# A change to a kernel

A Trainium2 kernel in Tile for eight cores. Each change is traced through the code before it is run; then its result is given, and at the end why.

## The inputs

From the reference program:

~~~python
kernel_name = 'mk_rec_standalone_d1_rec_r8_d2d4fa'
_drawn_inputs = setup_float32
def setup_float32(seed: int=0):
    np.random.seed(seed)
    _w = jnp.asarray
    def _rec_inputs():
        import jax
        import jax.numpy as jnp
        _rk = jax.random.key(0)
        r_x = -0.000292821 + 1.00034 * jax.random.normal(jax.random.fold_in(_rk, 1), (512, 64, 64), jnp.float32)
        return r_x
    r_x = _rec_inputs()
    def _L0_rec_setup():
        import jax, jax.numpy as jnp
        import numpy as np
        B, F, D = (1024, 64, 64)
        key = jax.random.key(0)
        ks = jax.random.split(key, 7)
        return {'x': jax.random.normal(ks[0], (B, F, D), dtype=jnp.float32), 'W1': jax.random.normal(ks[1], (F, F * F), dtype=jnp.float32) * 0.02, 'b1': jax.random.normal(ks[2], (F,), dtype=jnp.float32) * 0.02, 'W2': jax.random.normal(ks[3], (F, F * F), dtype=jnp.float32) * 0.02, 'b2': jax.random.normal(ks[4], (F,), dtype=jnp.float32) * 0.02, 'Wfc': jax.random.normal(ks[5], (1, 2 * F), dtype=jnp.float32) * 0.02, 'bfc': jax.random.normal(ks[6], (1,), dtype=jnp.float32) * 0.02}
    _L0_rec_all = _L0_rec_setup()
    _L0_rec_in = {k: v for k, v in _L0_rec_all.items() if k in ('W1', 'b1', 'W2', 'b2', 'Wfc', 'bfc')}
    del _L0_rec_all
    return {'r_x': r_x, 'L0_rec_W1': _L0_rec_in['W1'], 'L0_rec_b1': _L0_rec_in['b1'], 'L0_rec_W2': _L0_rec_in['W2'], 'L0_rec_b2': _L0_rec_in['b2'], 'L0_rec_Wfc': _L0_rec_in['Wfc'], 'L0_rec_bfc': _L0_rec_in['bfc']}
def setup_float32(seed=0):
    import zlib
    import numpy as np
    out = dict(_drawn_inputs(seed))
    spreads = {}
    factors = {'L0_rec_b2': 4.598}
    for name, (base, spread) in spreads.items():
        noise = np.random.default_rng([zlib.crc32(name.encode()), seed]).standard_normal(out[name].shape)
        drawn = base * np.exp(spread * noise) if base else spread * noise
        out[name] = jnp.asarray(drawn.astype(out[name].dtype))
    for name, factor in factors.items():
        out[name] = (out[name] * factor).astype(out[name].dtype)
    return out
def setup_inputs():
    return {k: jnp.asarray(v).astype(jnp.bfloat16) for k, v in setup_float32(0).items()}
~~~

## The kernel

This version passes the check below.

~~~python
import contextlib
import ml_dtypes
import numpy as np
import concourse.bass as bass
import concourse.tile as tile
from concourse import mybir
BF = mybir.dt.bfloat16
F32 = mybir.dt.float32
AF = mybir.ActivationFunctionType
ALU = mybir.AluOpType
ET = mybir.EngineType
CHUNKS = ([(k // 2, 128 * k, 128) for k in range(4)] + [(k, 256 * k, 256) for k in range(2, 7)]
          + [(7, 1792, 128), (7, 1920, 128)])
NCH = len(CHUNKS)
C4 = 1024
DIRECT0 = 2
POOL_TILES = (2, 2, 2, 2)
BATCH_A = ((0, 1), (2, 3))
BATCH_C = ((1, 2), (3, 0))
BATCH_D = ((0, 2), (1, 3))
def input_shard_spec():
    return {"r_x": (("core_a", "core_b", "hbm"), None, None)}
def off_rows(c, cp, a2):
    return [(16 * c + 8 * a2 + r, 16 * cp + q) for q in range(16) for r in range(8)]
def within_rows(grp, part):
    o = 32 * grp
    if part == 0:
        return [(o + 16 * c + u, o + 16 * c + 8 + v) for c in range(2) for u in range(8) for v in range(8)]
    rows = [(o + 16 * c + 8 * h + u, o + 16 * c + 8 * h + 4 + v)
            for h in range(2) for c in range(2) for u in range(4) for v in range(4)]
    rows += [(o + 16 * c + 4 * m + u, o + 16 * c + 4 * m + 2 + v)
             for u in range(2) for c in range(2) for m in range(4) for v in range(2)]
    rows += [(o + 2 * m, o + 2 * m + 1) for m in range(16)]
    return rows + [None] * 16
def tiles():
    ts = [off_rows(*BATCH_A[g], a2) for g in range(2) for a2 in range(2)]
    ts += [within_rows(g, p) for g in range(2) for p in range(2)]
    ts += [off_rows(*BATCH_C[g], a2) for g in range(2) for a2 in range(2)]
    ts += [off_rows(*BATCH_D[g], a2) for g in range(2) for a2 in range(2)]
    return ts
def constants():
    ts = tiles()
    sel4 = np.zeros((4, 32, 4, 128), np.float32)
    sel2 = np.zeros((2, 64, 8, 128), np.float32)
    selt = np.zeros((128, 16, 64), np.float32)
    for t, rows in enumerate(ts):
        for m, pr in enumerate(rows):
            for i in pr or ():
                selt[m, t, i] = -1.0
                if t >= 8:
                    sel2[:, i, t - 8, m] = 1.0
                else:
                    grp, kind = (t // 2) % 2, 2 * (t // 4) + t % 2
                    sel4[grp::2, i - 32 * grp, kind, m] = 1.0
    bf = ml_dtypes.bfloat16
    ident = np.concatenate([np.eye(64), np.eye(64)], 0)
    return (sel4.reshape(128, 4, 128).astype(bf), sel2.reshape(128, 8, 128).astype(bf),
            selt.astype(bf), ident.astype(bf))
def kernel(tc, ins, outs):
    nc = tc.nc
    x, W1, b1, W2, b2, Wfc, bfc = (ins[k] for k in (
        "r_x", "L0_rec_W1", "L0_rec_b1", "L0_rec_W2", "L0_rec_b2", "L0_rec_Wfc", "L0_rec_bfc"))
    out = outs[0]
    sel4_d, sel2_d, selt_d, id_d = (
        nc.inline_tensor(v, name=n) for v, n in zip(constants(), ("sel4_c", "sel2_c", "selt_c", "id_c")))
    with contextlib.ExitStack() as es:
        cp = es.enter_context(tc.sbuf_pool(name="const", bufs=1))
        xp = es.enter_context(tc.sbuf_pool(name="xp", bufs=4))
        hp = es.enter_context(tc.sbuf_pool(name="hp", bufs=3))
        zp = es.enter_context(tc.sbuf_pool(name="zp", bufs=4))
        zsp = es.enter_context(tc.sbuf_pool(name="zsp", bufs=8))
        dp = es.enter_context(tc.tile_pool(name="dp", bufs=1, space=bass.MemoryType.DRAM))
        accp = es.enter_context(tc.psum_pool(name="accp", bufs=1))
        sqp = es.enter_context(tc.psum_pool(name="sqp", bufs=3))
        es.enter_context(tc.manual_schedule(engines={ET.PE, ET.Activation, ET.DVE, ET.Pool, ET.SP}))
        xs = cp.tile([128, 2048], BF, name="xs")
        xs2 = cp.tile([128, 2048 - C4], BF, name="xs2")
        xh = cp.tile([128, 2, 2, 2048], BF, name="xh")
        sel4 = cp.tile([128, 4, 128], BF, name="sel4")
        sel2 = cp.tile([128, 8, 128], BF, name="sel2")
        selt = cp.tile([128, 16, 64], BF, name="selt")
        ident = cp.tile([128, 64], BF, name="ident")
        wn = cp.tile([128, 4096], BF, name="wn")
        wp1 = cp.tile([64, 16, 128], BF, name="wp1")
        wdg = cp.tile([64, 64], BF, name="wdg")
        wp2 = cp.tile([128, 4096], BF, name="wp2")
        w1t = cp.tile([128, 16, 64], BF, name="w1t")
        w1d = cp.tile([128, 4, 64], BF, name="w1d")
        w2t = cp.tile([128, 32, 64], BF, name="w2t")
        wsq = cp.tile([128, 2, 2, 64], BF, name="wsq")
        bias = cp.tile([128, 2], BF, name="bias")
        wf = cp.tile([64, 1], BF, name="wf")
        wf2 = cp.tile([128, 1], BF, name="wf2")
        wfp = cp.tile([64, 15], BF, name="wfp")
        wfp2 = cp.tile([128, 2, 15], BF, name="wfp2")
        bfct = cp.tile([8, 1], BF, name="bfct")
        y = cp.tile([8, 8], F32, name="y")
        mine = cp.tile([8, 8], BF, name="mine")
        every = cp.tile([8, 8, 8], BF, name="every")
        h1 = [cp.tile([64, 2 * n], BF, name=f"h1_{k}") for k, (_, _, n) in enumerate(CHUNKS)]
        h2 = [cp.tile([128, n], BF, name=f"h2_{k}") for k, (_, _, n) in enumerate(CHUNKS)]
        scr = [dp.tile([8, 8, 2, n], BF, name=f"scr{k}") for k, (_, _, n) in enumerate(CHUNKS)]
        xv = x[:, :, :].rearrange("(g b) i d -> g i b d", g=2)
        def load_xs(eng, c0, n):
            for g in range(2):
                eng.dma_start(xs[64 * g:64 * g + 64, c0:c0 + n].rearrange("i (b d) -> i b d", d=64),
                              xv[g, :, c0 // 64:(c0 + n) // 64, :])
        def store_scr(k):
            _, c0, n = CHUNKS[k]
            for g in range(2):
                nc.sync.dma_start(scr[k][:, :, g, :].rearrange("r a n -> a r n"), xs[64 * g:64 * g + 64, c0:c0 + n])
        X = [None] * NCH
        H = [None] * NCH
        def load_x(k):
            n = CHUNKS[k][2]
            X[k] = xp.tile([128, 8, 2 * n], BF, name="X")
            src = scr[k][:, :, :, :].rearrange("r a g n -> r (a g n)").unsqueeze(0).to_broadcast([16, 8, 16 * n])
            nc.sync.dma_start(X[k][:].rearrange("p a n -> p (a n)"), src)
        def load_xh(c0, c1, eng=nc.sync):
            n = c1 - c0
            for b in range(2):
                for g in range(2):
                    p0 = 64 * g + 16 * (b + 2)
                    eng.dma_start(xh[:, b, g, c0:c0 + n], xs[p0:p0 + 16, c0:c0 + n].unsqueeze(1).to_broadcast([16, 8, n]))
        def twice(ap):
            return ap.unsqueeze(0).to_broadcast([2] + list(ap.shape))
        def load_xs2(c0, n):
            for g in range(2):
                for d, s, m in ((0, 16, 48), (48, 0, 16)):
                    nc.sync.dma_start(xs2[64 * g + d:64 * g + d + m, c0:c0 + n],
                                      xs[64 * g + s:64 * g + s + m, C4 + c0:C4 + c0 + n])
        nc.sync.dma_start(wn[0:64, :], W1[:, :])
        load_xs(nc.sync, 0, 256)
        nc.sync.dma_start(wn[64:128, :], W2[:, :])
        load_xs(nc.sync, 256, 256)
        for k in range(2):
            store_scr(k)
        load_x(0)
        for k in range(2, 4):
            store_scr(k)
        nc.gpsimd.dma_start(sel4[:], sel4_d[:, :, :])
        nc.gpsimd.dma_start(ident[:], id_d[:, :])
        nc.gpsimd.dma_start(sel2[:], sel2_d[:, :, :])
        nc.gpsimd.dma_start(selt[:], selt_d[:, :, :])
        nc.gpsimd.dma_start(bias[:, 0:1], twice(b1[:].unsqueeze(1)))
        nc.vector.memset(wp1[:, 4:8, :], 0.0)
        nc.vector.memset(wsq[:], 0.0)
        nc.vector.memset(wfp[:], 0.0)
        nc.vector.memset(wfp2[:], 0.0)
        def flat(base, dims):
            ap = wn[0:64, 0:1]
            return bass.AP(tensor=ap.tensor, offset=ap.offset + base, ap=[list(ap.ap[0])] + [[s, n] for s, n in dims])
        def padd(eng, t, lo, i0, j0, di, dj, shape):
            n = int(np.prod(shape))
            o_ = wp1[:, t:, :].rearrange("o t m -> o (t m)")[:, lo:lo + n]
            nm = "abc"[:len(shape)]
            o_ = o_.rearrange(f"o ({' '.join(nm)}) -> o {' '.join(nm)}", **dict(zip(nm, shape)))
            d1 = [(64 * i + j, s) for i, j, s in zip(di, dj, shape)]
            d2 = [(64 * j + i, s) for i, j, s in zip(di, dj, shape)]
            eng.tensor_tensor(o_, flat(64 * i0 + j0, d1), flat(64 * j0 + i0, d2), op=ALU.add)
        def sym_off(eng, t0, pairs):
            for n_, (c, cp_) in enumerate(pairs):
                padd(eng, t0 + 2 * n_, 0, 16 * c, 16 * cp_, (8, 0, 1), (0, 1, 0), (2, 16, 8))
        def sym_within(eng, g):
            o = 32 * g
            padd(eng, 4 + 2 * g, 0, o, o + 8, (16, 1, 0), (16, 0, 1), (2, 8, 8))
            for h in range(2):
                padd(eng, 5 + 2 * g, 32 * h, o + 8 * h, o + 8 * h + 4, (16, 1, 0), (16, 0, 1), (2, 4, 4))
            for u in range(2):
                padd(eng, 5 + 2 * g, 64 + 16 * u, o + u, o + 2, (16, 4, 0), (16, 4, 1), (2, 4, 2))
            padd(eng, 5 + 2 * g, 96, o, o + 1, (2,), (2,), (16,))
        W1P = []
        def prep_w1(half):
            if not half:
                W1P.append(accp.tile([128, 16, 64], BF, name="acc2"))
            ps = W1P[0]
            for t in range(8 * half, 8 * half + 8):
                nc.tensor.transpose(ps[:, t, :], wp1[:, t, :], ident[0:64, :])
            nc.vector.tensor_scalar(w1t[:, 8 * half:8 * half + 8, :], ps[:, 8 * half:8 * half + 8, :], 0.5, None, op0=ALU.mult)
        def prep_wsq():
            ps = accp.tile([128, 512], F32, name="acc2")
            cps = [[ps[64 * g:64 * g + 64, 64 * v:64 * v + 64] for g in range(2)] for v in range(2)]
            for g in range(2):
                nc.tensor.matmul(cps[1][g], lhsT=wdg[:], rhs=ident[0:64, :], start=True, stop=False)
            for t in range(16):
                for g in range(2):
                    nc.tensor.matmul(cps[1][g], lhsT=selt[:, t, :], rhs=w1t[:, t, :], start=False, stop=(t == 15))
            for t in range(12, 16):
                for g in range(2):
                    nc.tensor.matmul(cps[0][g], lhsT=selt[:, t, :], rhs=w1t[:, t, :], start=(t == 12), stop=(t == 15))
            for g in range(2):
                nc.vector.tensor_copy(wsq[64 * g:64 * g + 64, 1, g, :], cps[1][g])
            return cps
        def prep_wsq0(cps):
            for g in range(2):
                nc.vector.tensor_tensor(wsq[64 * g:64 * g + 64, 0, g, :], wsq[64 * g:64 * g + 64, 1, g, :], cps[0][g],
                                        op=ALU.subtract)
            nc.vector.tensor_scalar(w1d[:], w1t[:, 12:16, :], 2.0, None, op0=ALU.mult)
        def prep_w2_perm(eng, b):
            v2 = wn[64:128, :].rearrange("o (a r b q) -> o a b q r", r=8, a=8, q=16, b=4)
            eng.tensor_copy(
                wp2[64:128, 1024 * b:1024 * b + 1024].rearrange("o (a q r) -> o a q r", a=8, q=16), v2[:, :, b])
        def prep_w2_t(half):
            ps = accp.tile([128, 16, 64], BF, name="acc2")
            for n_ in range(16):
                tt = 16 * half + n_
                nc.tensor.transpose(ps[:, n_, :], wp2[64:128, tt * 128:(tt + 1) * 128], ident[64:128, :])
            nc.vector.tensor_copy(w2t[:, 16 * half:16 * half + 16, :], ps[:])
        acc1 = [None] * NCH
        acc2 = [None] * NCH
        PS, ZS, XQ, ZD, Z = {}, {}, {}, {}, {}
        def adds(k, bt):
            _, c0, n = CHUNKS[k]
            PS[k, bt] = [sqp.tile([128, 2, 512], F32, name="sq") for _ in range(2)]
            for t2 in range(2):
                if bt < 2 or (bt == 2 and c0 >= C4):
                    src = xs[:, c0:c0 + n] if bt < 2 else xs2[:, c0 - C4:c0 - C4 + n]
                    for g in range(2):
                        for grp in range(2):
                            p0 = 64 * g + 32 * grp
                            nc.tensor.matmul(PS[k, bt][g][:, grp, t2 * n:(t2 + 1) * n],
                                             lhsT=sel4[p0:p0 + 32, 2 * (bt % 2) + t2, :], rhs=src[p0:p0 + 32, :],
                                             start=True, stop=True, tile_position=(p0, 0))
                else:
                    for grp in range(2):
                        for g in range(2):
                            nc.tensor.matmul(PS[k, bt][g][:, grp, t2 * n:(t2 + 1) * n],
                                             lhsT=sel2[64 * g:64 * g + 64, 4 * (bt - 2) + 2 * grp + t2, :],
                                             rhs=xs[64 * g:64 * g + 64, c0:c0 + n], start=True, stop=True)
        def squares(k, bt):
            n = CHUNKS[k][2]
            ZS[k, bt] = [zsp.tile([128, 2, 2 * n], BF, name="zs") for _ in range(2)]
            for g in range(2):
                nc.scalar.activation(ZS[k, bt][g][:], PS[k, bt][g][:, :, 0:2 * n], AF.Square)
        def contr1(k, bt):
            n = CHUNKS[k][2]
            if bt == 0:
                acc1[k] = accp.tile([128, 512], F32, name="acc1")
            for grp in range(2):
                for t2 in range(2):
                    for g in range(2):
                        nc.tensor.matmul(acc1[k][64 * g:64 * g + 64, 0:n], lhsT=w1t[:, 4 * bt + 2 * grp + t2, :],
                                         rhs=ZS[k, bt][g][:, grp, t2 * n:(t2 + 1) * n],
                                         start=(bt == 0 and grp == 0 and t2 == 0),
                                         stop=(bt == 3 and grp == 1 and t2 == 1))
        def xsquare(k):
            _, c0, n = CHUNKS[k]
            XQ[k] = zsp.tile([128, n], BF, name="xq", bufs=3)
            nc.vector.tensor_tensor(XQ[k][:], xs[:, c0:c0 + n], xs[:, c0:c0 + n], op=ALU.mult)
        def contr_sq(k):
            n = CHUNKS[k][2]
            v = 0 if k >= DIRECT0 else 1
            for g in range(2):
                nc.tensor.matmul(acc1[k][64 * g:64 * g + 64, 0:n], lhsT=wsq[:, v, g, :], rhs=XQ[k][:],
                                 start=False, stop=False)
        def direct(k):
            _, c0, n = CHUNKS[k]
            ZD[k] = zsp.tile([128, 4, 2, n], BF, name="zdir", bufs=2)
            for grp, (c, cp_) in enumerate(BATCH_D):
                nc.vector.tensor_tensor(
                    ZD[k][:, 2 * grp:2 * grp + 2], X[k][:, 2 * c:2 * c + 2].rearrange("p a (g n) -> p a g n", g=2),
                    xh[:, cp_ - 2, :, c0:c0 + n].unsqueeze(1).to_broadcast([128, 2, 2, n]), op=ALU.mult)
        def contr_dir(k):
            n = CHUNKS[k][2]
            for t in range(4):
                for g in range(2):
                    nc.tensor.matmul(acc1[k][64 * g:64 * g + 64, 0:n], lhsT=w1d[:, t, :], rhs=ZD[k][:, t, g, :],
                                     start=False, stop=(t == 3))
        def evac(l, k):
            n = CHUNKS[k][2]
            if l == 0:
                for g in range(2):
                    nc.scalar.activation(h1[k][:, g * n:(g + 1) * n], acc1[k][64 * g:64 * g + 64, 0:n], AF.Relu,
                                         bias=bias[64 * g:64 * g + 64, 0:1])
            else:
                nc.scalar.activation(h2[k][:], acc2[k][:, 0:n], AF.Relu, bias=bias[:, 1:2])
        def load_h(k):
            n = CHUNKS[k][2]
            H[k] = hp.tile([128, 4, 2 * n], BF, name="H")
            for b in range(4):
                nc.sync.dma_start(H[k][:, b, :], h1[k][16 * b:16 * b + 16, :].unsqueeze(1).to_broadcast([16, 8, 2 * n]))
        def products(k, b):
            n = CHUNKS[k][2]
            npl = POOL_TILES[b]
            nd = 8 - npl
            zd = zp.tile([128, 8, 2 * n], BF, name="zd")
            zg = zp.tile([128, 2, 2 * n], BF, name="zg")
            Z[k, b] = (zd, zg)
            h = H[k][:, b, :].unsqueeze(1)
            nc.gpsimd.tensor_tensor(zg[:, 0:npl], X[k][:, nd:8], h.to_broadcast([128, npl, 2 * n]), op=ALU.mult)
            nc.vector.tensor_tensor(zd[:, 0:nd], X[k][:, 0:nd], h.to_broadcast([128, nd, 2 * n]), op=ALU.mult)
        def contr2(k, b):
            n = CHUNKS[k][2]
            nd = 8 - POOL_TILES[b]
            if b == 0:
                acc2[k] = accp.tile([128, 512], F32, name="acc2")
            for a in range(8):
                z = Z[k, b][0][:, a] if a < nd else Z[k, b][1][:, a - nd]
                for g in range(2):
                    nc.tensor.matmul(acc2[k][64 * g:64 * g + 64, 0:n], lhsT=w2t[:, b * 8 + a, :],
                                     rhs=z[:, g * n:(g + 1) * n], start=(b == 0 and a == 0), stop=(b == 3 and a == 7))
        def finish1(k):
            evac(0, k)
            load_h(k)
            if k == 0:
                load_x(1)
            if k + 2 < NCH:
                load_x(k + 2)
            if k == 1:
                load_xs(nc.sync, 512, 512)
            if k == 2:
                load_xs(nc.sync, 1024, 1024)
            if 1 <= k and k + 3 < NCH:
                store_scr(k + 3)
            if k == 3:
                load_xs2(0, 1024)
            if k in (2, 4, 6):
                load_xh(256 * k, 256 * k + 512)
        def l1_item(k, s):
            if s < 3 or k < DIRECT0:
                adds(k, s)
                squares(k, s)
                if s == 0:
                    xsquare(k)
            else:
                direct(k)
        def l1_contr(k, s):
            if s < 3 or k < DIRECT0:
                if s == 3:
                    contr_sq(k)
                contr1(k, s)
            else:
                contr_sq(k)
                contr_dir(k)
            if s == 3:
                finish1(k)
        POOLED = {}
        def pool_rows(l, k, first=False, last=False):
            if first:
                POOLED[0] = sqp.tile([128, 2, 512], F32, name="sq")
            row, c0, n = CHUNKS[k]
            o = POOLED[0][0:8, 0, :].rearrange("p (g n) -> p g n", g=2)[:, :, c0 % 256:c0 % 256 + n]
            if l == 0:
                nc.tensor.matmul(o, lhsT=wfp[:, 7 - row:15 - row], rhs=h1[k][:].rearrange("p (g n) -> p g n", g=2),
                                 start=first, stop=last)
            else:
                for g in range(2):
                    nc.tensor.matmul(o[:, g, :], lhsT=wfp2[:, g, 7 - row:15 - row], rhs=h2[k][:],
                                     start=first, stop=last and g == 1)
        sym_off(nc.vector, 0, BATCH_A)
        sym_within(nc.gpsimd, 0)
        sym_within(nc.vector, 1)
        sym_off(nc.gpsimd, 14, BATCH_D[1:])
        sym_off(nc.vector, 8, BATCH_C)
        sym_off(nc.vector, 12, BATCH_D[:1])
        nc.vector.tensor_copy(wdg[:], flat(0, [(65, 64)]))
        for b in (0, 2):
            prep_w2_perm(nc.gpsimd, b)
        load_xh(256, 512, nc.gpsimd)
        l1_item(0, 0)
        l1_item(0, 1)
        prep_w1(0)
        l1_item(0, 2)
        prep_w1(1)
        l1_item(0, 3)
        l1_contr(0, 0)
        l1_contr(0, 1)
        cps = prep_wsq()
        l1_item(1, 0)
        l1_contr(0, 2)
        l1_contr(0, 3)
        for b in (1, 3):
            prep_w2_perm(nc.vector, b)
        prep_wsq0(cps)
        l1_item(1, 1)
        l1_contr(1, 0)
        prep_w2_t(0)
        l1_item(1, 2)
        l1_contr(1, 1)
        prep_w2_t(1)
        l1_item(1, 3)
        l1_contr(1, 2)
        prev1, prev2 = (1, 3), None
        for k in range(NCH):
            for b in range(4):
                if k + 2 < NCH:
                    l1_item(k + 2, b)
                if prev1:
                    l1_contr(*prev1)
                prev1 = (k + 2, b) if k + 2 < NCH else None
                products(k, b)
                if k == 0 and b == 1:
                    nc.sync.dma_start(bias[:, 1:2], twice(b2[:].unsqueeze(1)))
                    nc.sync.dma_start(wf2[:], twice(Wfc[0, 64:128].unsqueeze(1)))
                    nc.sync.dma_start(wf[:], Wfc[0, 0:64].unsqueeze(1))
                    nc.sync.dma_start(bfct[:], bfc[:].unsqueeze(0).to_broadcast([8, 1]))
                if k == 1 and b == 3:
                    nc.vector.tensor_copy(wfp[:, 7:8], wf[:])
                    for g in range(2):
                        nc.vector.tensor_copy(wfp2[64 * g:64 * g + 64, g, 7:8], wf2[64 * g:64 * g + 64, :])
                if prev2:
                    contr2(*prev2)
                    if prev2[1] == 3:
                        evac(1, prev2[0])
                if k == NCH - 2:
                    for n_ in range(3 * b, min(3 * b + 3, NCH)):
                        pool_rows(0, (n_ + 4) % NCH, first=(n_ == 0))
                if k == NCH - 1:
                    for n_ in range(3 * b, min(3 * b + 3, NCH - 2)):
                        pool_rows(1, n_)
                    if b == 2:
                        pool_rows(1, NCH - 2)
                prev2 = (k, b)
        contr2(*prev2)
        evac(1, prev2[0])
        pool_rows(1, NCH - 1, last=True)
        pl = POOLED[0]
        nc.vector.tensor_reduce(y[:], pl[0:8, 0, :].rearrange("p (b d) -> p b d", d=64), axis=mybir.AxisListType.X, op=ALU.add)
        nc.vector.tensor_scalar(mine[:], y[:], bfct[:], None, op0=ALU.add)
        with tc.collective(replica_groups=[list(range(8))], shared_outs=[every[:]], sems=1) as cc:
            (recv,) = cc.sems
            cc.remote_dma_broadcast_einops(every[:], mine[:], remote_sem=recv, repeat="R p f -> S p R f")
            cc.wait_inc(recv, 16, acquire=[every[:]])
        nc.sync.dma_start(out[:, 0].rearrange("(rg k b) -> k rg b", k=8, b=4), every[:].rearrange("k r (g b) -> k (r g) b", g=2))
~~~

## The check

Each version is built for the chip and then run in the instruction-level simulator with its race detector on. The run must end, and the outputs must be finite and agree with the reference within bounds. A version can fail by a data race, a semaphore race, a deadlock, NaN or inf, wrong values, a read of memory that it has not written, or a refusal by the build. The simulator fills memory that was never written with NaN and refuses most reads of bytes that still belong to an earlier tile. Tile gives a tile its slot at its first write; tiles of one tag take their slots in the order in which the code first writes them, while other ready work may be reordered; a deadlock over slots is found when the kernel is built.

## Change 1, to the kernel above

~~~diff
--- before.py
+++ after.py
@@ -13,7 +13,7 @@
           + [(7, 1792, 128), (7, 1920, 128)])
 NCH = len(CHUNKS)
 C4 = 1024
-DIRECT0 = 2
+DIRECT0 = 3
 POOL_TILES = (2, 2, 2, 2)
 BATCH_A = ((0, 1), (2, 3))
 BATCH_C = ((1, 2), (3, 0))
@@ -89,8 +89,7 @@
         w2t = cp.tile([128, 32, 64], BF, name="w2t")
         wsq = cp.tile([128, 2, 2, 64], BF, name="wsq")
         bias = cp.tile([128, 2], BF, name="bias")
-        wf = cp.tile([64, 1], BF, name="wf")
-        wf2 = cp.tile([128, 1], BF, name="wf2")
+        wf = cp.tile([128, 1], BF, name="wf")
         wfp = cp.tile([64, 15], BF, name="wfp")
         wfp2 = cp.tile([128, 2, 15], BF, name="wfp2")
         bfct = cp.tile([8, 1], BF, name="bfct")
@@ -133,11 +132,13 @@
         load_xs(nc.sync, 0, 256)
         nc.sync.dma_start(wn[64:128, :], W2[:, :])
         load_xs(nc.sync, 256, 256)
-        for k in range(2):
-            store_scr(k)
+        store_scr(0)
+        store_scr(1)
+        load_xs(nc.sync, 512, 512)
+        load_xs(nc.sync, 1024, 1024)
+        store_scr(2)
         load_x(0)
-        for k in range(2, 4):
-            store_scr(k)
+        store_scr(3)
         nc.gpsimd.dma_start(sel4[:], sel4_d[:, :, :])
         nc.gpsimd.dma_start(ident[:], id_d[:, :])
         nc.gpsimd.dma_start(sel2[:], sel2_d[:, :, :])
@@ -185,11 +186,11 @@
             for t in range(16):
                 for g in range(2):
                     nc.tensor.matmul(cps[1][g], lhsT=selt[:, t, :], rhs=w1t[:, t, :], start=False, stop=(t == 15))
+            for g in range(2):
+                nc.vector.tensor_copy(wsq[64 * g:64 * g + 64, 1, g, :], cps[1][g])
             for t in range(12, 16):
                 for g in range(2):
                     nc.tensor.matmul(cps[0][g], lhsT=selt[:, t, :], rhs=w1t[:, t, :], start=(t == 12), stop=(t == 15))
-            for g in range(2):
-                nc.vector.tensor_copy(wsq[64 * g:64 * g + 64, 1, g, :], cps[1][g])
             return cps
         def prep_wsq0(cps):
             for g in range(2):
@@ -241,8 +242,7 @@
                     for g in range(2):
                         nc.tensor.matmul(acc1[k][64 * g:64 * g + 64, 0:n], lhsT=w1t[:, 4 * bt + 2 * grp + t2, :],
                                          rhs=ZS[k, bt][g][:, grp, t2 * n:(t2 + 1) * n],
-                                         start=(bt == 0 and grp == 0 and t2 == 0),
-                                         stop=(bt == 3 and grp == 1 and t2 == 1))
+                                         start=(bt == 0 and grp == 0 and t2 == 0), stop=False)
         def xsquare(k):
             _, c0, n = CHUNKS[k]
             XQ[k] = zsp.tile([128, n], BF, name="xq", bufs=3)
@@ -252,7 +252,7 @@
             v = 0 if k >= DIRECT0 else 1
             for g in range(2):
                 nc.tensor.matmul(acc1[k][64 * g:64 * g + 64, 0:n], lhsT=wsq[:, v, g, :], rhs=XQ[k][:],
-                                 start=False, stop=False)
+                                 start=False, stop=True)
         def direct(k):
             _, c0, n = CHUNKS[k]
             ZD[k] = zsp.tile([128, 4, 2, n], BF, name="zdir", bufs=2)
@@ -265,7 +265,7 @@
             for t in range(4):
                 for g in range(2):
                     nc.tensor.matmul(acc1[k][64 * g:64 * g + 64, 0:n], lhsT=w1d[:, t, :], rhs=ZD[k][:, t, g, :],
-                                     start=False, stop=(t == 3))
+                                     start=False, stop=False)
         def evac(l, k):
             n = CHUNKS[k][2]
             if l == 0:
@@ -302,14 +302,8 @@
         def finish1(k):
             evac(0, k)
             load_h(k)
-            if k == 0:
-                load_x(1)
-            if k + 2 < NCH:
-                load_x(k + 2)
-            if k == 1:
-                load_xs(nc.sync, 512, 512)
-            if k == 2:
-                load_xs(nc.sync, 1024, 1024)
+            for j in ((1,), (2,), (3, 4), (5,))[k] if k < 4 else range(k + 2, min(k + 3, NCH)):
+                load_x(j)
             if 1 <= k and k + 3 < NCH:
                 store_scr(k + 3)
             if k == 3:
@@ -326,13 +320,11 @@
                 direct(k)
         def l1_contr(k, s):
             if s < 3 or k < DIRECT0:
-                if s == 3:
-                    contr_sq(k)
                 contr1(k, s)
             else:
-                contr_sq(k)
                 contr_dir(k)
             if s == 3:
+                contr_sq(k)
                 finish1(k)
         POOLED = {}
         def pool_rows(l, k, first=False, last=False):
@@ -354,30 +346,30 @@
         sym_off(nc.vector, 8, BATCH_C)
         sym_off(nc.vector, 12, BATCH_D[:1])
         nc.vector.tensor_copy(wdg[:], flat(0, [(65, 64)]))
-        for b in (0, 2):
-            prep_w2_perm(nc.gpsimd, b)
-        load_xh(256, 512, nc.gpsimd)
+        prep_w2_perm(nc.gpsimd, 1)
+        nc.gpsimd.dma_start(bias[:, 1:2], twice(b2[:].unsqueeze(1)))
+        load_xh(384, 512, nc.gpsimd)
         l1_item(0, 0)
         l1_item(0, 1)
         prep_w1(0)
+        prep_w1(1)
         l1_item(0, 2)
-        prep_w1(1)
+        l1_contr(0, 0)
         l1_item(0, 3)
-        l1_contr(0, 0)
         l1_contr(0, 1)
+        for b in (0, 2, 3):
+            prep_w2_perm(nc.vector, b)
         cps = prep_wsq()
         l1_item(1, 0)
         l1_contr(0, 2)
+        prep_w2_t(0)
         l1_contr(0, 3)
-        for b in (1, 3):
-            prep_w2_perm(nc.vector, b)
+        l1_item(1, 1)
         prep_wsq0(cps)
-        l1_item(1, 1)
         l1_contr(1, 0)
-        prep_w2_t(0)
+        prep_w2_t(1)
         l1_item(1, 2)
         l1_contr(1, 1)
-        prep_w2_t(1)
         l1_item(1, 3)
         l1_contr(1, 2)
         prev1, prev2 = (1, 3), None
@@ -389,15 +381,13 @@
                     l1_contr(*prev1)
                 prev1 = (k + 2, b) if k + 2 < NCH else None
                 products(k, b)
-                if k == 0 and b == 1:
-                    nc.sync.dma_start(bias[:, 1:2], twice(b2[:].unsqueeze(1)))
-                    nc.sync.dma_start(wf2[:], twice(Wfc[0, 64:128].unsqueeze(1)))
-                    nc.sync.dma_start(wf[:], Wfc[0, 0:64].unsqueeze(1))
+                if k == 3 and b == 2:
+                    nc.sync.dma_start(wf[:], Wfc[0, :].unsqueeze(1))
                     nc.sync.dma_start(bfct[:], bfc[:].unsqueeze(0).to_broadcast([8, 1]))
-                if k == 1 and b == 3:
-                    nc.vector.tensor_copy(wfp[:, 7:8], wf[:])
+                if k == 5 and b == 3:
+                    nc.vector.tensor_copy(wfp[:, 7:8], wf[0:64, :])
                     for g in range(2):
-                        nc.vector.tensor_copy(wfp2[64 * g:64 * g + 64, g, 7:8], wf2[64 * g:64 * g + 64, :])
+                        nc.vector.tensor_copy(wfp2[64 * g:64 * g + 64, g, 7:8], wf[64:128, :])
                 if prev2:
                     contr2(*prev2)
                     if prev2[1] == 3:
~~~

### Trace

1. Hunks in the diff's order.
 - `DIRECT0 = 3`: chunk 2 leaves the `direct` path; this touches `sq`, `zs`, `xh` and the `wsq` variant.
 - `wf` becomes [128, 1] and `wf2` goes.
 - Prologue: all `load_xs` move forward, and `store_scr(2)` comes before `load_x(0)`.
 - `prep_wsq`: the copies of `cps[1]` move ahead of the `cps[0]` matmuls.
 - `contr1`, `contr_dir`, `contr_sq`: the stop flag moves, and `contr_sq` now runs last.
 - `finish1`: new `load_x` table, with 4 slots of `X`.
 - Setup sequence: `prep_w2_perm` is split differently, `bias[:, 1:2]` is loaded early, `load_xh(384, 512)` is narrower, and `prep_w1`, `prep_w2_t` and `prep_wsq0` are reordered around the `acc2` tag.
 - Tail loads of `wf` and `bfct` move to k=3, b=2, and the `wfp` copies to k=5, b=3.

2. Does chunk 2 find its operands on the add/square path? `l1_item(2, 3)` calls `adds(2, 3)`. With c0=256 and bt=3 it takes the `sel2` branch, index 4·1+2·grp+t2, which is 4 to 7 of 8. `contr1(2, 3)` uses `w1t` tiles 12 to 15, and `contr_sq(2)` takes `v = 1`. Chunk 2 keeps n=256, so two t2 pieces fill 512 columns of a bank. Closed by the `adds` else branch.

3. Does `direct(3)` still have `xh`? Chunk 3 is (3, 384, 128), and `load_xh(384, 512, nc.gpsimd)` covers exactly its columns. No printed path reads 256:384 any more. Chunk 4 reads 512:768, written by `load_xh(256 * k, 256 * k + 512)` at k=2. Coverage is complete.

4. Who writes the wider `wf`? `nc.sync.dma_start(wf[:], Wfc[0, :].unsqueeze(1))` moves 128 values into 128 partitions at k=3, b=2, ahead of the copies at k=5. For g=0 the copy goes from partitions 64–127 to 0–63. Each operand keeps its 64 partitions on dim 0, with start 64 or 0, and there is one SBUF input. `pool_rows` first reads `wfp` at k = NCH − 2 = 9. Values and names agree.

5. Do the accumulation flags still hold? The only `start=True` for `acc1[k]` is at bt=0, grp=0, t2=0, once for each g, and g=0 and g=1 lie in different quadrants. The last matmul is now `contr_sq` with `stop=True`, placed before `finish1`. The Trainium skill's PSUM page says the last flag has no observable effect on the chip; in any case the flagged matmul is last in code. No fault.

6. Does moving the `cps[1]` copy hurt? VectorE reads the bank that PE writes next for `cps[0]`. Tile serializes a same-bank pair of engines within one tensor, so the later matmuls wait for the copies. `start=(t == 12)` clears the bits of a bank whose `cps[1]` group is already finished, and the data stays. The values are sound.

7. Do the `load_x` calls follow their stores? `finish1(0)` loads 1 and `finish1(1)` loads 2, both stored in the prologue. `finish1(2)` loads 3 and 4; scr4 is stored by `finish1(1)`. `finish1(3)` loads 5, stored by `finish1(2)`. `finish1(4)` loads 6, stored by `finish1(3)`; `finish1(8)` loads 10, stored by `finish1(7)`; k=9 and 10 give empty ranges.
 `X[4]` is the fifth tile and needs slot 0, last read by `products(0, 3)`. `finish1(2)` is issued at k=1, b=0, after those products, so the SP wait can be met. `direct(3)` comes at k=1, b=3, after `X[3]` was assigned.

8. Now the setup order on `acc2`. `accp` has `bufs=1`, and `acc2` is used for the `prep_w1` tile, the `prep_wsq` tile, each `prep_w2_t` tile and every `acc2[k]`. Each takes 2 KiB per partition, one bank. `sqp` holds 3 tiles of 2 banks, so 6 + `acc1` + `acc2` = 8 banks: there is a single `acc2` slot.

9. Walk its owners. `prep_w1(0)` and `prep_w1(1)` share one tile, last read by the `w1t` scale in half 1, which precedes `prep_wsq` in code. `prep_wsq` then takes the slot and returns `cps`. Its last reader is not in that function: `prep_wsq0` holds `cps[0][g], op=ALU.subtract)`.
 The new sequence is `cps = prep_wsq()`, `l1_item(1, 0)`, `l1_contr(0, 2)`, `prep_w2_t(0)`, `l1_contr(0, 3)`, `l1_item(1, 1)`, `prep_wsq0(cps)`.
 So the next `acc2` tile is first written while the old tile still has readers to come.

10. Can that first write obtain a slot? The first `nc.tensor.transpose(ps[:, n_, :], ...)` of `prep_w2_t(0)` needs the slot, and the slot is released only after every accessor of the `cps` tile, the two subtracts included. The subtracts run on VectorE. Ahead of them in VectorE's code order stands `nc.vector.tensor_copy(w2t[:, 16 * half:16 * half + 16, :], ps[:])` of the same `prep_w2_t(0)`, and that copy needs the 16 transposes.
 The cycle is transposes → release of `cps` → subtract → (VectorE order) copy → transposes.

11. Could VectorE run the subtract first? `tc.manual_schedule(engines={ET.PE, ET.Activation, ET.DVE, ET.Pool, ET.SP})` names PE and DVE, which reads as code order kept on both. The scheduler internals are not printed; the name and engine set are what the code shows. The subtract itself has no other obstacle: its inputs are `wsq` variant 1 and `cps[0]`, both complete. Only queue order holds it back, and that is enough for the cycle. The old order put `prep_wsq0(cps)` before `prep_w2_t(0)`, which kept the slot's chain acyclic.

12. Remaining places, briefly. `wp2` for `prep_w2_t(0)` needs blocks b=0 (VectorE) and b=1 (Pool), both written before it. `zs` has 8 slots: four items of chunk 0 fill them, and contractions 0 and 1 come before `l1_item(1, 0)`. `l1_item(1, 1)` follows contractions 2 and 3. `bias[:, 1:2]` is loaded before its first use in `evac(1, 0)`. These close.

13. Weighing: every data path traced holds its values, and no unwritten read was found. The one fault is the single `acc2` slot, requested by `prep_w2_t(0)` while `prep_wsq0` still has to read the earlier tile from behind the dependent copy on VectorE. It is met on every schedule that keeps the listed engine order, and the slot cycle would be reported when the kernel is built. The forecast is a deadlock.

Verdict before the run: it deadlocks (chance of passing: 4 in 100).

### Result

The version deadlocked.

~~~text
concourse.bass_interp.DeadlockException: Deadlock detected!
Tile acc2_395 (needed by I-396, InstMatmult from kernel.py::208) is waiting for a slot of tag 'acc2' (without tag= or offset=, a tile's tag is its name) of pool 'accp' (bufs=1); all of that tag's slots are held by acc2_326.
If the tiles on a line above must be live at the same time, raise bufs= for their tag or give some of them another tag.
Core 0, ins I-397, InstMatmult from kernel.py::208 deadlocked waiting for instruction I-396, InstMatmult from kernel.py::208 to start in instruction I-397
Core 0, ins I-398, InstMatmult from kernel.py::208 deadlocked waiting for instruction I-397, InstMatmult from kernel.py::208 to start in instruction I-398
Core 0, ins I-400, InstMatmult from kernel.py::208 deadlocked waiting for instruction I-399, InstMatmult from kernels/tile_own_2
~~~

## Trying a fix

Steps 8 to 10 found it: `acc2_395`, first written by I-396, is the `prep_w2_t(0)` tile, and its holder `acc2_326` is the `cps` tile. I-397, I-398 and I-400 queue behind on PE. `prep_wsq0(cps)` must precede `prep_w2_t(0)`; `bufs=2` would need a ninth bank.

~~~diff
--- before.py
+++ after.py
@@ -363,8 +363,8 @@
         l1_item(1, 0)
         l1_contr(0, 2)
+        prep_wsq0(cps)
         prep_w2_t(0)
         l1_contr(0, 3)
         l1_item(1, 1)
-        prep_wsq0(cps)
         l1_contr(1, 0)
         prep_w2_t(1)
~~~

Both subtracts now stand on VectorE ahead of the `w2t` copy and need only matmuls already issued by `prep_wsq`, so the `cps` tile frees its slot before the transposes. PSUM stays at 8 banks. `wsq` variant 0 and `w1d` are merely written earlier and first used by chunk 3. The remaining owners of `acc2`, the `X` slots and the `xh` coverage recount cleanly; a second fault hidden by the build deadlock is the small risk left. Chance of passing: 92 in 100.

The patched version passed the check.

The pass confirms that the subtracts standing first cure the fault and that no second fault hid behind it for the check; it was not run on a chip. The patch gives up only the late place of `prep_wsq0(cps)`; moving `prep_w2_t(0)` below it would also break the ring. The forecast's "need only matmuls already issued by `prep_wsq`" is false: the subtracts also read `wsq` variant 1, copied on VectorE.

## Why change 1 failed

A slot is released only after the last access to its tile. That rule is Tile's, and the build applies it while it orders the instructions. In the original passing kernel `prep_wsq0(cps)` stood before `prep_w2_t(0)`, so the last readers of `cps` never stood behind work of the next `acc2` tile.

On a chip. The build stops while the instructions are being ordered, so no program exists and nothing reaches a chip.

The trace in hindsight. Steps 8 to 10 decided it, and they hold: one slot, the late reader in `prep_wsq0`, and the VectorE copy in front of it. The forecast of a deadlock was right.

Two steps hold false numbers, neither on the path to the cause. Step 2: "Chunk 2 keeps n=256, so two t2 pieces fill 512 columns". `CHUNKS[2]` is (1, 256, 128), so n is 128 and the two pieces fill 256 columns. Step 3 calls chunk 3 "(3, 384, 128)"; it is (1, 384, 128), since its row is 3 // 2. Step 1 also says that "all `load_xs` move forward"; only the calls for columns 512 and 1024 move, and the first two stay where they were.

Step 11 rested on an unprinted scheduler, reading `tc.manual_schedule` as order kept on VectorE; the deadlock agrees with it. The patched version keeps the other changes of change 1, so the doubts of steps 2 to 7 and 12 are settled for the check.

To carry over. When a reorder moves a helper that returns PSUM views of a single-slot tag, find the last reader of those views and check that nothing it waits for, by data or by the order kept on its engine, depends on the first write of the next tile of that tag. Placing the reader before that write in the code is the simple way to meet this.
